# A change to a kernel

A Trainium2 kernel in raw Bass. Each change is traced through the code before it is run; then its result is given, and at the end why.

## The inputs

From the reference program:

~~~python
kernel_name = 'mk_adj_resnorm_d4_adj_r2_1a0648'
~~~

The reference program's inputs, by name, type and shape:

~~~text
x: float32 [3327, 64]
adj: float32 [3327, 3327]
L0_gnn_weights: float32 [4, 64, 64]
L0_gnn_bias: float32 [64]
L1_gnn_t: float32 [1]
L1_gnn_B: float32 [64, 64]
L1_gnn_W1: float32 [65, 128]
L1_gnn_b1: float32 [128]
L1_gnn_W2: float32 [128, 64]
L1_gnn_b2: float32 [64]
L2_gnn_weight: float32 [64, 64]
L2_gnn_bias: float32 [64]
L3_gnn_weight: float32 [64, 64]
L3_gnn_bias: float32 [64]
~~~

## The kernel

This version passes the check below. Parts that the changes do not touch are left out, as marked.

~~~python
import struct
from contextlib import ExitStack
import concourse.bass as bass
from concourse import mybir
F32 = mybir.dt.float32
BF16 = mybir.dt.bfloat16
U16 = mybir.dt.uint16
I32 = mybir.dt.int32
ALU = mybir.AluOpType
ACT = mybir.ActivationFunctionType
AX_X = mybir.AxisListType.X
P = 128
N = 3327
D = 64
NB = (N + P - 1) // P
NP = NB * P
HB = NB // 2
EPS = 1e-5
CHUNKS = [(0, 4), (4, 3), (7, 3), (10, 3)]
NC = len(CHUNKS)
PAIRS = NB // 2
assert sum(c for _, c in CHUNKS) == HB and NB % 2 == 0
CUT = 100
UNIT = 128
DIAG = 128
MASK_BIAS = float(UNIT * CUT - UNIT * DIAG)
UNSCALE = 2.0 ** 27
NEAR = 0.5
ROOT = 1.39459825
MID = -0.04442543
FAR = 1.32681359 ** 2
C3 = -0.40685946
TANH_CLIP = 1.0 - 1e-5
MIN_NORM = 1e-15
SMALL = 0.0625
SERIES = [1 / 11, 1 / 9, 1 / 7, 1 / 5, 1 / 3, 1.0]
COLS = {}
# ... lines 38 to 42 left out
NCONST = _at
SLOT = NB * P
STEP6 = 4
SLOTS6 = 8
FULL6 = NB // STEP6
REST6 = NB - FULL6 * STEP6
ON_POOL = [jb % 2 == 0 for jb in range(NB)]
NF = D + 3
KA, KB = 2 * D, D + 16
RING = 4
QUARTER = P // 4
S_RING = HB
AHEAD6 = 6
LN_STEPS = 11
ROOT_AT = (1, 21)
FIN_ALL = 13
RS_RING = 6
def rs_buf(s):
    return s % RS_RING
def rs_gap(s):
    return RS_RING if s >= RS_RING else next(d for d in range(1, HB + 1) if (s - d) % HB % RS_RING == s)
def bf16_parts(v):
    parts = []
    for _ in range(3):
# ... lines 67 to 71 left out
ROOT_PARTS = bf16_parts(struct.unpack("<f", struct.pack("<f", ROOT))[0])
def gnn_kernel(nc, a_blocks, xt, wcat, consts, tri, out):
    with ExitStack() as ctx:
        def sb(name, shape, dt=F32):
            return ctx.enter_context(nc.sbuf_tensor(name, shape, dt))
        def sem(name):
            return ctx.enter_context(nc.semaphore(name))
        slots = sb("slots", [P, HB * SLOT])
        REGION = NB * D
        work = sb("work", [P, 5 * REGION])
        cst = sb("cst", [P, NCONST])
        tri_sb = sb("tri_sb", [P, 3, P], BF16)
        stats = sb("stats", [P, NB, 6])
        small = sb("small", [P, 8, NB])
# ... lines 86 to 88 left out
        banks = ctx.enter_context(nc.psum_tensor("banks", [P, 8, 512], F32))
        hbias = cols[:, 9:10]
        def const(name, rows=P):
            a, b = COLS[name]
            return cst[0:rows, a:b]
# ... lines 94 to 96 left out
        xt_sb = slots[0:D + 1, (HB - 1) * SLOT:HB * SLOT]
        def words(a, n):
            return work[:, a:a + n]
        def region(n):
            return words((n + 1) * REGION, REGION)
        def halves(n):
            return region(n).rearrange("p (h w) -> p h w", h=2)
        def rows(n, h, s0, cnt):
            return halves(n)[:, h, s0 * D:(s0 + cnt) * D]
        def blocks(n):
            return region(n).rearrange("p (b c) -> p b c", c=D)
        doubled = words(0, REGION).rearrange("p (j c) -> p j c", c=D)
        wcat_sb = work[0:D + 1, 0:4 * D]
        u_all = words(REGION, 4 * REGION).rearrange("p (u b c) -> p u b c", u=4, c=D)
        XW3, XW2, XW1, XW0 = 0, 1, 2, 3
        X1, X2 = 1, 3
        yt_w = (512, 384)
        yt = [words(REGION + 512 * n, yt_w[n]) for n in range(2)]
        assert all(cnt * P <= yt_w[c % 2] for c, (_, cnt) in enumerate(CHUNKS))
        rsp = words(REGION + sum(yt_w), RS_RING * P).rearrange("p (b i) -> p b i", i=P)
        zx = words(0, 512).rearrange("p (b c) -> p b c", c=P)
        zxt = words(512, 512)
        ht = words(1024, 512)
        SPL_W = 3 * D // 2
        seven, ten = CHUNKS[2][0], CHUNKS[3][0]
        spl_at = {0: 3 * REGION, HB: 2 * REGION - seven * SPL_W, HB + seven: 3 * REGION + HB * SPL_W, HB + ten: 0}
        assert REGION + 512 + yt_w[1] + seven * SPL_W <= 2 * REGION and (HB + ten - seven) * SPL_W <= REGION
        assert sum(yt_w) + RS_RING * P <= REGION
        def split_of(j, cnt=1):
            first = max(b for b in spl_at if b <= j)
            return words(spl_at[first] + (j - first) * SPL_W, cnt * SPL_W).bitcast(BF16).rearrange("p (j c) -> p j c", c=3 * D)
        at = (HB - ten) * SPL_W
# ... lines 129 to 134 left out
        nf = words(0, NB * (D + 1)).rearrange("p (b c) -> p b c", c=D + 1)
        at = NB * (D + 1)
        v3 = words(at, REGION).rearrange("p (b c) -> p b c", c=D)
# ... lines 138 to 140 left out
        agg_flat = words(at + 512, 4 * D)
        tmp6 = words(at + 768, 4 * D).rearrange("p (b c) -> p b c", c=D)
        aggt = words(at + 1024, 2 * P)
        parts = words(at + 1280, 128).bitcast(BF16)[:, 0:NB * 9].rearrange("p (b c) -> p b c", c=9)
        ex = words(at + 1408, 512)
        assert at + 1920 <= (X2 + 1) * REGION
        x3 = blocks(X2)
        t8 = SLOTS6 * SLOT
        ua, ub, va, vb = (slots[0:k, t8 + n * SLOT // 2:t8 + (n + 1) * SLOT // 2].bitcast(BF16)
                          for n, k in enumerate((KA, KB, KA, KB)))
        nat_w = (KA + KB) // 2 * NB
        nu, nv = (slots[:, t8 + 2 * SLOT + n * nat_w:t8 + 2 * SLOT + (n + 1) * nat_w].bitcast(BF16)
                  .rearrange("p (b c) -> p b c", c=KA + KB) for n in range(2))
        assert 2 * nat_w <= 2 * SLOT
        st = [slots[:, t8 + 2 * SLOT + 512 * n:t8 + 2 * SLOT + 512 * (n + 1)] for n in range(S_RING)]
        sq = [slots[:, t8 + 4 * SLOT + 512 * n:t8 + 4 * SLOT + 512 * (n + 1)] for n in range(2)]
        assert 512 * S_RING <= 2 * SLOT
# ... lines 158 to 177 left out
        ln_c = sem("norm_chain")
        ve = sem("variance_ready")
# ... lines 180 to 191 left out
        nat = sem("features_ready")
        ft_t = sem("features_turned")
        ft_c = sem("features_copied")
        g_done = sem("forms_done")
        q_done = sem("squares_done")
        t_rdy = sem("weights_before_a")
        sd_rdy = sem("s_ready_vector")
# ... lines 199 to 204 left out
        e6, b6, z6, t6, c6, o6, y6 = (sem(f"ball_{n}") for n in (
            "sum_in_sbuf", "sum_turned", "agg_ready", "agg_turned", "turned_in_sbuf", "out", "out_read"))
        a_used = sem("pass5_chunk_used")
        th = sem("act_result_ready")
        vr = sem("act_input_ready")
        fin = sem("final_chain")
        stored = sem("stored")
        block = ctx.enter_context(nc.Block())
        @block.sync
        def _(sp):
            sp.dma_start(xt_sb, xt).then_inc(x_ld, 16)
            sp.dma_start(wcat_sb, wcat).then_inc(x_ld, 16)
            sp.dma_start(cst[:, :], consts).then_inc(c_ld, 16)
            sp.dma_start(tri_sb[:, :, :], tri).then_inc(c_ld, 16)
            for s in range(HB):
                if s == HB - 1:
                    sp.wait_ge(u_ps, NB)
                sp.dma_start(a_flat[:, s], a_blocks[HB + s]).then_inc(ld[s], 16)
            for c, (s0, cnt) in enumerate(CHUNKS):
                for s in range(s0, s0 + cnt):
                    sp.wait_ge(prod, c + 1)
                    sp.wait_ge(rs_sum, s + 1)
                    sp.dma_start(a_flat[:, s], a_blocks[s]).then_inc(ld[s], 16)
            with sp.Fori(2, 5) as g:
                for c, (s0, cnt) in enumerate(CHUNKS):
                    for s in range(s0, s0 + cnt):
                        sp.wait_ge(prod, g * (2 * NC) + (c + 1 - 2 * NC))
                        sp.wait_ge(rs_sum, HB + s + 1)
                        sp.dma_start(a_flat[:, s], a_blocks[((g + 1) % 2) * HB + s]).then_inc(ld[s], 16)
            for c, (s0, cnt) in enumerate(CHUNKS):
                for s in range(s0, s0 + cnt):
                    sp.wait_ge(ci, 2 * NB * (c + 1))
                    sp.dma_start(a_flat[:, s], a_blocks[s]).then_inc(ld[s], 16)
            wide = slots[:, 0:SLOTS6 * SLOT].rearrange("p (t w) -> p t w", t=2)
            with sp.Fori(2, FULL6) as t:
                sp.wait_ge(a_used, t - 1)
                src = a_blocks[0:FULL6 * STEP6].rearrange("(t b) p w -> t p b w", b=STEP6)
                sp.dma_start(wide[:, t % 2].rearrange("p (b w) -> p b w", b=STEP6), src[t]).then_inc(ld6, 16)
                sp.wait_ge(ld6, 16 * t - 16)
                sp.sem_inc(arrived, 1)
            sp.wait_ge(a_used, FULL6 - 1)
            sp.dma_start(a_flat[:, 0:REST6, :] if FULL6 % 2 == 0 else a_flat[:, STEP6:STEP6 + REST6, :],
                         a_blocks[FULL6 * STEP6:NB].rearrange("b p w -> p b w")).then_inc(ld6, 16)
            sp.wait_ge(ld6, 16 * (FULL6 - 1))
            sp.sem_inc(arrived, 1)
            sp.wait_ge(fin, FIN_ALL)
            full = N // P
            sp.dma_start(out[0:full * P].rearrange("(b p) c -> p b c", p=P), v3[:, 0:full, :]).then_inc(stored, 16)
            sp.dma_start(out[full * P:N], v3[0:N - full * P, full, :]).then_inc(stored, 16)
            sp.wait_ge(stored, 32)
        def a6(par, jb, cnt):
            return a_slot[:, par * STEP6:par * STEP6 + cnt, jb, :]
        def split(ap, cnt):
            return ap[:, 0:cnt * P].rearrange("p (b i) -> p b i", i=P)
        def over_chunks(eng, body):
            body(0, 0, STEP6, True, STEP6)
            with eng.Fori(0, FULL6 // 2 - 1) as pair:
                body(pair * 2 + 1, 1, STEP6, False, STEP6)
                body(pair * 2 + 2, 0, STEP6, False, STEP6)
            body(FULL6 - 1, 1, STEP6, False, REST6)
            body(FULL6, 0, REST6, False, 0)
        def form_bank(par, jb):
            return 4 + (par * NB + jb) % RING
        @block.gpsimd
        def _(pool):
            with pool.Fori(0, 6) as g:
                for s in range(HB):
                    pool.wait_ge(ld[s], 16 * g + 16)
                    pool.sem_inc(arrived, 1)
            pool.wait_ge(fl_i, 1)
            fast = pool.value_load(flag_i[0:1, 0:1], min_val=0, max_val=1)
            def weighted(t, par, cnt, first, nxt):
                for jb in range(NB):
                    if not ON_POOL[jb]:
                        continue
                    pool.wait_ge(arrived, t + (6 * HB - 1))
                    pool.wait_ge(t_rdy, t * NB + (RING + jb + 1))
                    s = split(st[jb % S_RING], cnt)
                    nc.gpsimd.tensor_tensor(s, s, a6(par, jb, cnt), ALU.mult).then_inc(sp_rdy, 1)
            with pool.If(fast != 0):
                over_chunks(pool, weighted)
            with pool.Else():
                pool.wait_ge(fl_i, 1)
        @block.tensor
        def _(pe):
# ... lines 290 to 326 left out
            def chunks_ready(signal, base):
                return {0: (signal, base + NC)} | {HB + s0: (signal, base + (NC + 1 + c)) for c, (s0, _) in enumerate(CHUNKS)}
            def last_chunk(c):
                return (c - 1) % NC
# ... lines 331 to 436 left out
            def aggregate(par, cnt, jb, s):
                side = jb % 2
                pe.matmul(banks[side * D:(side + 1) * D, par, 0:cnt * P], nf[:, jb, 0:D], s[:, 0:cnt * P],
                          start=(jb < 2), stop=(jb >= NB - 2))
            def last_column(cnt, jb, s):
                q = jb % 4
                pe.matmul(banks[q * QUARTER:(q + 1) * QUARTER, 3, 0:cnt * P], nf[:, jb, D + 1 - QUARTER:D + 1],
                          s[:, 0:cnt * P], start=(jb < 4), stop=(jb >= NB - 4)).then_inc(s_used, 1)
# ... lines 445 to 452 left out
            def turn6(t, cnt):
                pe.wait_ge(z6, t + 1)
                for i in range(cnt // 2):
                    last = pe.transpose(banks[:, 2, i * P:(i + 1) * P], agg_flat[:, i * P:(i + 1) * P], ident)
                last.then_inc(t6, 1)
# ... lines 458 to 463 left out
            def chunk_of(v, t, w):
                if isinstance(t, int):
                    return v[:, t * STEP6 * P:t * STEP6 * P + w]
                return v[:, 0:FULL6 * STEP6 * P].rearrange("p (t w) -> p t w", t=FULL6)[:, t, :]
            def forms(t, par, cnt, jb):
                pe.wait_ge(t_rdy, t * NB + (jb + 1))
                o = banks[:, form_bank(par, jb), 0:cnt * P]
                pe.matmul(o, ua[:, jb * P:(jb + 1) * P], chunk_of(va, t, cnt * P), start=True, stop=False)
                pe.matmul(o, ub[:, jb * P:(jb + 1) * P], chunk_of(vb, t, cnt * P), start=False, stop=True)\
                    .then_inc(g_done, 1)
            def near(t, par, cnt, first, nxt):
                for jb in range(NB):
                    if jb + AHEAD6 < NB:
                        forms(t, par, cnt, jb + AHEAD6)
                    elif nxt:
                        forms(t + 1, 1 - par, nxt, jb + AHEAD6 - NB)
                    if not first:
                        if jb == 5:
                            back6(t - 1, STEP6)
                        if jb == 12:
                            turn6(t - 1, STEP6)
                        if jb == 16:
                            out6(t - 1, STEP6)
                    if jb == 0:
                        pe.wait_ge(e6, t + 1)
                    done = sum(ON_POOL[:jb + 1])
                    if ON_POOL[jb]:
                        pe.wait_ge(sp_rdy, t * sum(ON_POOL) + done)
                    else:
                        pe.wait_ge(sd_rdy, t * (NB - sum(ON_POOL)) + (jb + 1 - done))
                    aggregate(par, cnt, jb, st[jb % S_RING])
                    if jb % 4 == 3 or jb == NB - 1:
                        if jb == 3:
                            pe.wait_ge(e6, t + 2)
                        for b in range(jb // 4 * 4, jb + 1):
                            last_column(cnt, b, st[b % S_RING])
            with pe.If(fast != 0):
                pe.wait_ge(nat, 1)
                turned = 0
                for src, off, k in ((nu, 0, KA), (nu, KA, KB), (nv, 0, KA), (nv, KA, KB)):
                    for b0 in range(0, NB, 8):
                        pe.wait_ge(ft_c, turned + 1)
                        for b in range(b0, min(b0 + 8, NB)):
                            last = pe.transpose(banks[0:k, 4 + turned % RING, :].bitcast(BF16)[:, (b - b0) * P:(b - b0 + 1) * P],
                                                src[:, b, off:off + k], tri_sb[:, 2, :])
                        last.then_inc(ft_t, 1)
                        turned += 1
                pe.wait_ge(ft_c, RING + turned)
                for jb in range(AHEAD6):
                    forms(0, 0, STEP6, jb)
                over_chunks(pe, near)
            with pe.Else():
                turned = 0
                for rnd in range(3):
                    pe.wait_ge(nat, rnd + 1)
                    for b0 in range(0, NB, 4):
                        pe.wait_ge(ft_c, turned + 1)
                        for b in range(b0, min(b0 + 4, NB)):
                            last = pe.transpose(banks[0:NF, 4 + turned % RING, (b - b0) * P:(b - b0 + 1) * P],
                                                gu[:, b, :], ident)
                        last.then_inc(ft_t, 1)
                        turned += 1
                pe.wait_ge(ft_c, RING + turned)
                def general(t, par, cnt, first, nxt):
                    for jb in range(NB):
                        pe.wait_ge(t_rdy, t * NB + (jb + RING))
                        for b, v in ((4, vt), (5, vt2)):
                            ins = pe.matmul(banks[:, b, 0:cnt * P], ut[:, jb * P:(jb + 1) * P], chunk_of(v, t, cnt * P),
                                            start=True, stop=True)
                        ins.then_inc(g_done, 1)
                        if not first:
                            if jb == 5:
# ... lines 536 to 550 left out
        def _(act):
# ... lines 552 to 560 left out
            def root(nb):
                act.activation(small[:, 3, 0:nb], small[:, 2, 0:nb], ACT.Sqrt).then_inc(rt, 1)
# ... lines 563 to 576 left out
            def tanh4(m, c):
                w = CHUNKS[c][1] * P
                act.wait_ge(h4, m + 1)
                act.activation(ht[:, 0:w], banks[:, 5, 0:w], ACT.Tanh, bias=hbias).then_inc(a4, 1)
# ... lines 581 to 601 left out
            with act.Fori(0, 2) as k:
                for c in range(NC):
                    for i in range(NB):
# ... lines 605 to 611 left out
                        if c == ROOT_AT[0] and i == ROOT_AT[1]:
                            with act.If(k != 0):
                                act.wait_ge(ve, 4 * NC + 1)
                                root(HB)
            sums5(2 * NC - 1, NC - 1)
            act.wait_ge(ve, 4 * NC + 2)
            root(HB)
            act.wait_ge(fl_i, 1)
            fast = act.value_load(flag_i[0:1, 0:1], min_val=0, max_val=1)
            def sums6(t, par, cnt):
                act.wait_ge(s_used, t * NB + (S_RING + NB))
                act.wait_ge(b6, t + 1)
                act.copy(ot[:, 0:cnt * P], banks[:, par, 0:cnt * P])
                act.copy(ex[:, 0:cnt * P], banks[:, 3, 0:cnt * P]).then_inc(e6, 1)
            def turned6(t, cnt):
                act.wait_ge(t6, t + 1)
                act.copy(aggt[:, 0:cnt // 2 * P], banks[:, 2, 0:cnt // 2 * P]).then_inc(c6, 1)
            def squares(t, par, cnt, first, nxt):
                for jb in range(NB):
                    w = cnt * P
                    act.wait_ge(g_done, t * NB + (jb + 1))
                    act.wait_ge(t_rdy, t * NB + (jb + RING - 1))
                    act.activation(sq[jb % 2][:, 0:w], banks[:, form_bank(par, jb), 0:w], ACT.Square,
                                   bias=cols[:, 10:11]).then_inc(q_done, 1)
                    if not first and jb == AHEAD6:
                        sums6(t - 1, 1 - par, STEP6)
                    if not first and jb == 19:
                        turned6(t - 1, STEP6)
            with act.If(fast != 0):
                turned = 0
                for dst, k in ((ua, KA), (ub, KB), (va, KA), (vb, KB)):
                    for b0 in range(0, NB, 8):
                        if turned % 2 == 0:
                            w = min(8, NB - b0) * P
                            act.wait_ge(ft_t, turned + 1)
                            act.wait_ge(ft_c, turned + RING)
                            act.copy(dst[:, b0 * P:b0 * P + w], banks[0:k, 4 + turned % RING, :].bitcast(BF16)[:, 0:w])\
                                .then_inc(ft_c, 1)
                        turned += 1
                over_chunks(act, squares)
            with act.Else():
                turned = 0
                for dst in (ut, vt, vt2):
                    for b0 in range(0, NB, 4):
                        w = min(4, NB - b0) * P
                        act.wait_ge(ft_t, turned + 1)
                        act.copy(dst[:, b0 * P:b0 * P + w], banks[0:NF, 4 + turned % RING, 0:w]).then_inc(ft_c, 1)
                        turned += 1
                def general(t, par, cnt, first, nxt):
                    with act.Fori(0, NB) as jb:
                        w = cnt * P
                        it = t * NB + jb
                        act.wait_ge(gv, 2 * it + 1)
                        act.activation(gen[3][:, 0:w], gen[2][:, 0:w], ACT.Sqrt).then_inc(ga, 1)
                        act.wait_ge(gv, 2 * it + 2)
                        act.activation(gen[5][:, 0:w], gen[4][:, 0:w], ACT.Ln, bias=1.0, scale=1.0)
# ... lines 668 to 675 left out
                            with act.Else():
                                act.wait_ge(fl_i, 1)
                over_chunks(act, general)
            sums6(FULL6, FULL6 % 2, REST6)
            turned6(FULL6, REST6)
            act.wait_ge(vr, 1)
            act.activation(small[:, 1, :], small[:, 0, :], ACT.Sqrt).then_inc(th, 1)
            act.wait_ge(vr, 2)
            act.activation(small[:, 5, :], small[:, 4, :], ACT.Tanh).then_inc(th, 1)
            act.wait_ge(ve, 4 * NC + 3)
            root(NB)
        @block.vector
        def _(dve):
            linked = [0]
            def chain(ins):
                linked[0] += 1
                ins.then_inc(link, 1)
                dve.wait_ge(link, linked[0])
            for s, n in ((u_sb, 1), (y_rdy, 2), (bk, 2), (freed, 2), (c4, 1), (a4, 1), (y4, 2), (c_done, 3), (w_rdy, RING),
# ... lines 695 to 710 left out
            def natural(c):
                return banks[:, 2 + c % 2, 0:CHUNKS[c][1] * D]
            def pass0(n, k, c):
                dve.wait_ge(bk, n + 3)
                o = rows(XW2, (k + 1) % 2, *CHUNKS[c])
                dve.scalar_tensor_tensor(o, natural(c), 2.0, o, ALU.mult, ALU.add).then_inc(freed, 1)
# ... lines 717 to 735 left out
            def norm(*args):
                for _ in norm_parts(*args):
                    pass
            def norm_parts(y, x, base, nb, roots):
                n = [0]
                def step(ins):
                    n[0] += 1
                    ins.then_inc(ln_c, 1)
                    dve.wait_ge(ln_c, base + n[0])
                def col(i):
                    return stats[:, 0:nb, i]
                mean, dif, var, std, rec = (small[:, i, 0:nb] for i in (0, 1, 2, 3, 4))
                dve.tensor_tensor(mean, col(1), col(4), ALU.add)
                dve.tensor_tensor(dif, col(1), col(4), ALU.subtract)
                step(dve.tensor_tensor(var, col(2), col(5), ALU.add))
                step(dve.tensor_scalar(mean, mean, 0.5, None, ALU.mult))
                step(dve.tensor_tensor(dif, dif, dif, ALU.mult))
                step(dve.scalar_tensor_tensor(var, dif, D / 4.0, var, ALU.mult, ALU.add))
                step(dve.tensor_scalar(var, var, 0.25 / D, EPS / 4, ALU.mult, ALU.add))
                dve.sem_inc(ve, 1)
                yield
                step(dve.tensor_tensor(x, y, mean.unsqueeze(2).to_broadcast([P, nb, D]), ALU.subtract))
                yield
                dve.wait_ge(rt, roots + 1)
                step(dve.reciprocal(rec, std))
                step(dve.tensor_tensor(rec, rec, var, ALU.mult))
                step(dve.tensor_tensor(std, std, rec, ALU.add))
                step(dve.reciprocal(rec, std))
                yield
                step(dve.tensor_tensor(x, x, rec.unsqueeze(2).to_broadcast([P, nb, D]), ALU.mult))
                assert n[0] == LN_STEPS
            def stats_of(ap, s0, cnt):
                for s in range(s0, s0 + cnt):
                    last = dve.bn_stats(stats[:, s, :], ap[:, (s - s0) * D:(s - s0 + 1) * D])
                return last
            def by_block(ap):
                return ap.rearrange("p (s c) -> p s c", c=D)
# ... lines 773 to 835 left out
            def squares_of(h, first, n, buf):
                b = h * HB + first
                chain(dve.tensor_tensor(by_block(buf), x3[:, b:b + n, :], x3[:, b:b + n, :], ALU.mult))
                chain(dve.tensor_reduce(nrm[:, b:b + n], by_block(buf), AX_X, ALU.add))
# ... lines 840 to 901 left out
            def factors():
                chain(dve.tensor_tensor(g1, g1, beta, ALU.mult))
                chain(dve.tensor_scalar(g1, g1, cols[:, 4:5], None, ALU.mult))
                chain(dve.tensor_tensor(bg1, bb, g1, ALU.mult))
            def some(t, cnt, ap, width):
                if isinstance(t, int):
                    return ap[:, t * STEP6 * width:(t * STEP6 + cnt) * width]
                return ap[:, 0:FULL6 * STEP6 * width].rearrange("p (t w) -> p t w", t=FULL6)[:, t, :]
            GATHER = 7
            def gather6(t, cnt):
                n = [0]
                def step(ins):
                    n[0] += 1
                    ins.then_inc(gl, 1)
                    dve.wait_ge(gl, t * GATHER + n[0])
                x = by_block(some(t, cnt, region(X2), D))
                o = banks[:, 2, 0:cnt * (D + 1)].rearrange("p (b c) -> p b c", c=D + 1)
                tmp, e = tmp6[:, 0:cnt, :], cols[:, 4:4 + cnt]
                dve.wait_ge(b6, t + 2)
                step(dve.tensor_tensor(tmp, o[:, :, 0:D], x, ALU.mult))
                step(dve.tensor_reduce(e, tmp, AX_X, ALU.add))
                step(dve.scalar_tensor_tensor(e, e, -2.0, o[:, :, D], ALU.mult, ALU.add))
                step(dve.tensor_tensor(e, e, some(t, cnt, g1, 1), ALU.mult))
                step(dve.tensor_tensor(tmp, x, e.unsqueeze(2).to_broadcast([P, cnt, D]), ALU.mult))
                step(dve.tensor_tensor(agg[:, 0:cnt, :], o[:, :, 0:D],
                                       some(t, cnt, bg1, 1).unsqueeze(2).to_broadcast([P, cnt, D]), ALU.mult))
                step(dve.tensor_tensor(agg[:, 0:cnt, :], agg[:, 0:cnt, :], tmp, ALU.subtract))
                dve.sem_inc(z6, 1)
                assert n[0] == GATHER
            def read6(t, cnt):
                dve.wait_ge(o6, t + 1)
                dve.tensor_tensor(by_block(some(t, cnt, words(NB * (D + 1), REGION), D)), by_block(banks[:, 2, 0:cnt * D]),
                                  const("lb3").unsqueeze(1).to_broadcast([P, cnt, D]), ALU.add).then_inc(y6, 1)
            def near(t, par, cnt, first, nxt):
                def times_a(jb):
                    s = split(st[jb % S_RING], cnt)
                    dve.wait_ge(arrived, t + (6 * HB - 1))
                    dve.wait_ge(t_rdy, t * NB + (RING + jb + 1))
                    dve.tensor_tensor(s, s, a6(par, jb, cnt), ALU.mult).then_inc(sd_rdy, 1)
                for jb in range(NB):
                    w = cnt * P
                    dve.wait_ge(q_done, t * NB + (jb + 1))
                    dve.wait_ge(s_used, t * NB + (jb + 1))
                    dve.scalar_tensor_tensor(st[jb % S_RING][:, 0:w], sq[jb % 2][:, 0:w], FAR,
                                             banks[:, form_bank(par, jb), 0:w], ALU.add, ALU.mult).then_inc(t_rdy, 1)
                    if jb and not ON_POOL[jb - 1]:
                        times_a(jb - 1)
                    if jb == NB - 1 and not ON_POOL[jb]:
                        times_a(jb)
                    if not first:
                        if jb == 3:
                            dve.wait_ge(sd_rdy, t * (NB - sum(ON_POOL)))
                            dve.wait_ge(sp_rdy, t * sum(ON_POOL))
                            dve.sem_inc(a_used, 1)
                        if jb == 12:
                            gather6(t - 1, STEP6)
                        if jb == 23:
                            read6(t - 1, STEP6)
            with dve.If(fast != 0):
                saved = linked[0]
                xb = nf[:, :, 0:D]
                chain(dve.tensor_copy(nu[:, :, 0:D], xb))
                dve.tensor_copy(nu[:, :, D:2 * D], nu[:, :, 0:D])
                chain(dve.tensor_tensor(nu[:, :, KA:KA + D], xb, nu[:, :, 0:D], ALU.subtract))
                dve.tensor_scalar(nv[:, :, 0:D], nu[:, :, 0:D], -2.0, None, ALU.mult)
                dve.tensor_scalar(nv[:, :, D:2 * D], nu[:, :, KA:KA + D], -2.0, None, ALU.mult)
                dve.tensor_scalar(nv[:, :, KA:KA + D], nu[:, :, 0:D], -2.0, None, ALU.mult)
                r = tmp6.rearrange("p b c -> p (b c)")[:, 0:NB]
                for at_, src in ((0, nb_), (3, beta)):
                    chain(dve.tensor_copy(parts[:, :, at_], src))
                    chain(dve.tensor_tensor(r, src, parts[:, :, at_], ALU.subtract))
                    chain(dve.tensor_copy(parts[:, :, at_ + 1], r))
                    chain(dve.tensor_tensor(parts[:, :, at_ + 2], r, parts[:, :, at_ + 1], ALU.subtract))
                chain(dve.tensor_copy(parts[:, :, 6:9], parts[:, :, 0:3]))
                ex = KA + D
                for i, (a, b) in enumerate(((0, 0), (0, 1), (1, 0), (1, 1), (0, 2), (2, 0))):
                    dve.tensor_copy(nu[:, :, ex + i:ex + i + 7:6], parts[:, :, a:a + 4:3])
                    dve.tensor_copy(nv[:, :, ex + i:ex + i + 7:6], parts[:, :, 3 + b:3 + b + 4:3])
                dve.memset(nu[:, :, ex + 12:ex + 15], 1.0)
                dve.memset(nu[:, :, ex + 15:ex + 16], 0.0)
                for i, part in enumerate(ROOT_PARTS):
                    dve.memset(nv[:, :, ex + 12 + i:ex + 13 + i], -part)
                dve.memset(nv[:, :, ex + 15:ex + 16], 0.0).then_inc(nat, 1)
                factors()
                turned = 0
                for dst, k in ((ua, KA), (ub, KB), (va, KA), (vb, KB)):
                    for b0 in range(0, NB, 8):
                        if turned % 2 == 1:
                            w = min(8, NB - b0) * P
                            dve.wait_ge(ft_t, turned + 1)
                            dve.wait_ge(ft_c, turned + RING)
                            dve.tensor_copy(dst[:, b0 * P:b0 * P + w], banks[0:k, 4 + turned % RING, :].bitcast(BF16)[:, 0:w])\
                                .then_inc(ft_c, 1)
                        turned += 1
                over_chunks(dve, near)
                linked[0], saved = saved, linked[0]
            with dve.Else():
                NT = (NB + 3) // 4
                chain(dve.memset(gu[:, :, D + 1:D + 3], 1.0))
                chain(dve.tensor_copy(gu[:, :, 0:D], x3))
                dve.tensor_copy(gu[:, :, D], nrm).then_inc(nat, 1)
                dve.wait_ge(ft_c, RING + NT)
                chain(dve.memset(gu[:, :, D + 2:D + 3], 0.0))
                chain(dve.memset(gu[:, :, D:D + 1], 1.0))
                dve.tensor_scalar(gu[:, :, 0:D], x3, -2.0, None, ALU.mult)
                dve.tensor_copy(gu[:, :, D + 1], nrm).then_inc(nat, 1)
                dve.wait_ge(ft_c, RING + 2 * NT)
                chain(dve.memset(gu[:, :, D + 1:D + 2], 1.0))
                dve.tensor_copy(gu[:, :, D], nrm).then_inc(nat, 1)
                factors()
                KG = 26
# ... lines 1013 to 1017 left out
                        def step(ins):
                            n[0] += 1
                            ins.then_inc(gc, 1)
                            dve.wait_ge(gc, it * KG + n[0])
# ... lines 1022 to 1061 left out
                            with dve.Else():
                                dve.wait_ge(fl_i, 1)
                over_chunks(dve, general)
            gather6(FULL6, REST6)
            read6(FULL6, REST6)
            nf_ = [0]
            def fstep(ins):
                nf_[0] += 1
                ins.then_inc(fin, 1)
                dve.wait_ge(fin, nf_[0])
            dve.wait_ge(y6, FULL6 + 1)
            sqo = nf[:, :, 0:D]
            ss, root, rec, vn, tanh = (small[:, i, :] for i in (0, 1, 2, 4, 5))
            fstep(dve.tensor_tensor(sqo, v3, v3, ALU.mult))
            fstep(dve.tensor_reduce(ss, sqo, AX_X, ALU.add))
            dve.sem_inc(vr, 1)
            dve.wait_ge(th, 1)
            fstep(dve.tensor_scalar(root, root, MIN_NORM, None, ALU.max))
            fstep(dve.reciprocal(rec, root))
            fstep(dve.tensor_tensor(rec, rec, ss, ALU.mult))
            fstep(dve.tensor_tensor(vn, rec, root, ALU.add))
            fstep(dve.tensor_scalar(vn, vn, 0.5, MIN_NORM, ALU.mult, ALU.max))
            dve.sem_inc(vr, 1)
            fstep(dve.reciprocal(rec, vn))
            dve.wait_ge(th, 2)
            fstep(dve.tensor_tensor(rec, rec, tanh, ALU.mult))
            fstep(dve.tensor_tensor(v3, v3, rec.unsqueeze(2).to_broadcast([P, NB, D]), ALU.mult))
            fstep(dve.tensor_tensor(v3, v3, x3, ALU.add))
            fstep(stats_of(words(NB * (D + 1), REGION), 0, NB))
            norm(v3, v3, (4 * NC + 2) * LN_STEPS, NB, 4 * NC + 2)
            dve.sem_inc(fin, 1)
            assert nf_[0] + 1 == FIN_ALL
def kernel(**inputs):
    import numpy as np
    import ml_dtypes
    import concourse.bacc as _bacc
    from concourse import mybir as _mybir
    from concourse.bass_utils import run_bass_kernel_spmd as _run
    g = {k: np.ascontiguousarray(v) for k, v in inputs.items()}
    f32 = np.float32
    adj = np.zeros((NP, NP), f32)
    adj[:N, :N] = g["adj"]
    a_blocks = np.ascontiguousarray(adj.reshape(NB, P, NB, P).transpose(0, 3, 2, 1)).reshape(NB, P, NB * P)
    xt = np.zeros((D + 1, NP), f32)
    xt[:D, :N] = g["x"].T
    xt[D] = 1.0
    w = g["L0_gnn_weights"]
    wcat = np.zeros((D + 1, 4 * D), f32)
    for i, k in enumerate((3, 2, 1, 0)):
        wcat[:D, i * D:(i + 1) * D] = w[k]
    wcat[D, 3 * D:] = g["L0_gnn_bias"]
    consts = np.zeros((P, NCONST), f32)
    def put(name, a, row=0, col=0):
        first = COLS[name][0] + col
        consts[row:row + a.shape[0], first:first + a.shape[1]] = a
    put("ident", np.eye(P, dtype=f32))
    for half in (0, D):
        put("lw3", g["L3_gnn_weight"], half, half)
    put("sel", (np.arange(P) % QUARTER == QUARTER - 1).astype(f32)[:, None])
    for half in (0, D):
        put("fold", np.eye(D, dtype=f32), half)
        put("bt", g["L1_gnn_B"].T, half)
        put("lw2", g["L2_gnn_weight"], half)
    put("qb", g["L1_gnn_B"].T)
    put("qb", np.eye(D, dtype=f32), D)
    put("w1", g["L1_gnn_W1"][:D], D)
    put("w2", g["L1_gnn_W2"])
    for name, key in (("b2", "L1_gnn_b2"), ("lb2", "L2_gnn_bias"), ("lb3", "L3_gnn_bias")):
        put(name, np.repeat(g[key][None], P, 0))
    put("tcol", np.repeat(g["L1_gnn_t"][None], P, 0))
    put("w1t", g["L1_gnn_W1"][D][:, None])
    put("b1", g["L1_gnn_b1"][:, None])
    put("valid", (np.arange(P) < N - (NB - 1) * P).astype(f32)[:, None])
    put("one", np.ones((P, 1), f32))
    k, j = np.indices((P, P))
    t0 = np.where(k > j, -UNIT, 0) + np.where(k == j, UNIT * DIAG, 0)
    t1 = -UNIT - t0
    tri = np.stack([t0, t1, np.eye(P)], 1).astype(ml_dtypes.bfloat16)
    nc = _bacc.Bacc("TRN2", target_bir_lowering=False, num_devices=1)
    arrays = {"a_blocks": a_blocks, "xt": xt, "wcat": wcat, "consts": consts, "tri": tri}
    args = [nc.dram_tensor(n, a.shape, _mybir.dt.from_np(a.dtype), kind="ExternalInput").ap() for n, a in arrays.items()]
    args.append(nc.dram_tensor("out", (N, D), _mybir.dt.float32, kind="ExternalOutput").ap())
    gnn_kernel(nc, *args)
    r = _run(nc, [arrays], core_ids=[0])
    return r.results[0]["out"]
~~~

## The check

Each version is built for the chip and then run in the instruction-level simulator with its race detector on. The run must end, and the outputs must be finite and agree with the reference within bounds. A version can fail by a data race, a semaphore race, a deadlock, NaN or inf, wrong values, a read of memory that it has not written, or a refusal by the build. The simulator fills memory that was never written with NaN and refuses most reads of bytes that still belong to an earlier tile.

## Change 1, to the kernel above

~~~diff
--- before.py
+++ after.py
@@ -16,7 +16,7 @@
 NP = NB * P
 HB = NB // 2
 EPS = 1e-5
-CHUNKS = [(0, 4), (4, 3), (7, 3), (10, 3)]
+CHUNKS = [(0, 3), (3, 4), (7, 3), (10, 3)]
 NC = len(CHUNKS)
 PAIRS = NB // 2
 assert sum(c for _, c in CHUNKS) == HB and NB % 2 == 0
@@ -49,13 +49,16 @@
 ON_POOL = [jb % 2 == 0 for jb in range(NB)]
 NF = D + 3
 KA, KB = 2 * D, D + 16
+HALF_NAT = KB + D
 RING = 4
 QUARTER = P // 4
+EARLY_CHUNK = FULL6 - 1
 S_RING = HB
 AHEAD6 = 6
 LN_STEPS = 11
 ROOT_AT = (1, 21)
-FIN_ALL = 13
+FIN_STEPS = 12
+EARLY = (FULL6 - 2) * STEP6
 RS_RING = 6
 def rs_buf(s):
     return s % RS_RING
@@ -110,9 +113,8 @@
         u_all = words(REGION, 4 * REGION).rearrange("p (u b c) -> p u b c", u=4, c=D)
         XW3, XW2, XW1, XW0 = 0, 1, 2, 3
         X1, X2 = 1, 3
-        yt_w = (512, 384)
-        yt = [words(REGION + 512 * n, yt_w[n]) for n in range(2)]
-        assert all(cnt * P <= yt_w[c % 2] for c, (_, cnt) in enumerate(CHUNKS))
+        yt_w = [max(cnt for _, cnt in CHUNKS[n::2]) * P for n in range(2)]
+        yt = [words(REGION, yt_w[0]), words(REGION + yt_w[0], yt_w[1])]
         rsp = words(REGION + sum(yt_w), RS_RING * P).rearrange("p (b i) -> p b i", i=P)
         zx = words(0, 512).rearrange("p (b c) -> p b c", c=P)
         zxt = words(512, 512)
@@ -120,7 +122,7 @@
         SPL_W = 3 * D // 2
         seven, ten = CHUNKS[2][0], CHUNKS[3][0]
         spl_at = {0: 3 * REGION, HB: 2 * REGION - seven * SPL_W, HB + seven: 3 * REGION + HB * SPL_W, HB + ten: 0}
-        assert REGION + 512 + yt_w[1] + seven * SPL_W <= 2 * REGION and (HB + ten - seven) * SPL_W <= REGION
+        assert REGION + sum(yt_w) + seven * SPL_W <= 2 * REGION and (HB + ten - seven) * SPL_W <= REGION
         assert sum(yt_w) + RS_RING * P <= REGION
         def split_of(j, cnt=1):
             first = max(b for b in spl_at if b <= j)
@@ -141,17 +143,21 @@
         agg_flat = words(at + 512, 4 * D)
         tmp6 = words(at + 768, 4 * D).rearrange("p (b c) -> p b c", c=D)
         aggt = words(at + 1024, 2 * P)
-        parts = words(at + 1280, 128).bitcast(BF16)[:, 0:NB * 9].rearrange("p (b c) -> p b c", c=9)
-        ex = words(at + 1408, 512)
-        assert at + 1920 <= (X2 + 1) * REGION
+        parts = words(at + 1280, NB * 6).bitcast(BF16).rearrange("p (b c) -> p b c", c=12)
+        ex = words(at + 1440, 512)
+        assert 1280 + NB * 6 <= 1440 and at + 1952 <= (X2 + 1) * REGION
         x3 = blocks(X2)
+        SQUARES_AT = at + 1952
+        assert SQUARES_AT + EARLY * D <= (X2 + 1) * REGION
         t8 = SLOTS6 * SLOT
         ua, ub, va, vb = (slots[0:k, t8 + n * SLOT // 2:t8 + (n + 1) * SLOT // 2].bitcast(BF16)
                           for n, k in enumerate((KA, KB, KA, KB)))
-        nat_w = (KA + KB) // 2 * NB
-        nu, nv = (slots[:, t8 + 2 * SLOT + n * nat_w:t8 + 2 * SLOT + (n + 1) * nat_w].bitcast(BF16)
-                  .rearrange("p (b c) -> p b c", c=KA + KB) for n in range(2))
-        assert 2 * nat_w <= 2 * SLOT
+        nat_w = NB * HALF_NAT
+        natural_f = slots[:, t8 + 2 * SLOT:t8 + 2 * SLOT + nat_w].bitcast(BF16).rearrange("p (b u c) -> p b u c", u=2, c=HALF_NAT)
+        nu, nv = natural_f[:, :, 0, :], natural_f[:, :, 1, :]
+        tiles5 = ((va, nu, 0, KA, -2.0), (ub, nu, D, KB, 1.0), (ua, nv, 0, KA, 1.0), (vb, nv, D, KB, -2.0))
+        turns5 = [(b0, tile) for b0 in range(0, NB, 8) for tile in tiles5]
+        assert nat_w <= 2 * SLOT
         st = [slots[:, t8 + 2 * SLOT + 512 * n:t8 + 2 * SLOT + 512 * (n + 1)] for n in range(S_RING)]
         sq = [slots[:, t8 + 4 * SLOT + 512 * n:t8 + 4 * SLOT + 512 * (n + 1)] for n in range(2)]
         assert 512 * S_RING <= 2 * SLOT
@@ -192,6 +198,7 @@
         nat = sem("features_ready")
         ft_t = sem("features_turned")
         ft_c = sem("features_copied")
+        ft_v = sem("features_copied_vector")
         g_done = sem("forms_done")
         q_done = sem("squares_done")
         t_rdy = sem("weights_before_a")
@@ -247,11 +254,13 @@
                          a_blocks[FULL6 * STEP6:NB].rearrange("b p w -> p b w")).then_inc(ld6, 16)
             sp.wait_ge(ld6, 16 * (FULL6 - 1))
             sp.sem_inc(arrived, 1)
-            sp.wait_ge(fin, FIN_ALL)
-            full = N // P
-            sp.dma_start(out[0:full * P].rearrange("(b p) c -> p b c", p=P), v3[:, 0:full, :]).then_inc(stored, 16)
-            sp.dma_start(out[full * P:N], v3[0:N - full * P, full, :]).then_inc(stored, 16)
-            sp.wait_ge(stored, 32)
+            by_rows = out[0:(NB - 1) * P].rearrange("(b p) c -> p b c", p=P)
+            sp.wait_ge(fin, FIN_STEPS)
+            sp.dma_start(by_rows[:, 0:EARLY, :], v3[:, 0:EARLY, :]).then_inc(stored, 16)
+            sp.wait_ge(fin, 2 * FIN_STEPS)
+            sp.dma_start(by_rows[:, EARLY:, :], v3[:, EARLY:NB - 1, :]).then_inc(stored, 16)
+            sp.dma_start(out[(NB - 1) * P:N], v3[0:N - (NB - 1) * P, NB - 1, :]).then_inc(stored, 16)
+            sp.wait_ge(stored, 48)
         def a6(par, jb, cnt):
             return a_slot[:, par * STEP6:par * STEP6 + cnt, jb, :]
         def split(ap, cnt):
@@ -263,6 +272,8 @@
                 body(pair * 2 + 2, 0, STEP6, False, STEP6)
             body(FULL6 - 1, 1, STEP6, False, REST6)
             body(FULL6, 0, REST6, False, 0)
+        def is_early(t):
+            return isinstance(t, int) and t == EARLY_CHUNK
         def form_bank(par, jb):
             return 4 + (par * NB + jb) % RING
         @block.gpsimd
@@ -499,16 +510,15 @@
                             last_column(cnt, b, st[b % S_RING])
             with pe.If(fast != 0):
                 pe.wait_ge(nat, 1)
-                turned = 0
-                for src, off, k in ((nu, 0, KA), (nu, KA, KB), (nv, 0, KA), (nv, KA, KB)):
-                    for b0 in range(0, NB, 8):
-                        pe.wait_ge(ft_c, turned + 1)
-                        for b in range(b0, min(b0 + 8, NB)):
-                            last = pe.transpose(banks[0:k, 4 + turned % RING, :].bitcast(BF16)[:, (b - b0) * P:(b - b0 + 1) * P],
-                                                src[:, b, off:off + k], tri_sb[:, 2, :])
-                        last.then_inc(ft_t, 1)
-                        turned += 1
-                pe.wait_ge(ft_c, RING + turned)
+                for n, (b0, (_, src, off, k, _)) in enumerate(turns5):
+                    if n >= 4:
+                        pe.wait_ge(*((ft_c, RING + n // 2 - 1) if n % 2 == 0 else (ft_v, n // 2 - 1)))
+                    for b in range(b0, min(b0 + 8, NB)):
+                        last = pe.transpose(banks[0:k, n % 4, :].bitcast(BF16)[:, (b - b0) * P:(b - b0 + 1) * P],
+                                            src[:, b, off:off + k], tri_sb[:, 2, :])
+                    last.then_inc(ft_t, 1)
+                pe.wait_ge(ft_c, RING + len(turns5) // 2)
+                pe.wait_ge(ft_v, len(turns5) // 2)
                 for jb in range(AHEAD6):
                     forms(0, 0, STEP6, jb)
                 over_chunks(pe, near)
@@ -626,7 +636,17 @@
             def turned6(t, cnt):
                 act.wait_ge(t6, t + 1)
                 act.copy(aggt[:, 0:cnt // 2 * P], banks[:, 2, 0:cnt // 2 * P]).then_inc(c6, 1)
+            def final_acts(nth, nb):
+                act.wait_ge(vr, 2 * nth + 1)
+                act.activation(small[:, 1, 0:nb], small[:, 0, 0:nb], ACT.Sqrt).then_inc(th, 1)
+                yield
+                act.wait_ge(vr, 2 * nth + 2)
+                act.activation(small[:, 5, 0:nb], small[:, 4, 0:nb], ACT.Tanh).then_inc(th, 1)
+                yield
+                act.wait_ge(ve, 4 * NC + (3 + nth))
+                root(nb)
             def squares(t, par, cnt, first, nxt):
+                early = final_acts(0, EARLY)
                 for jb in range(NB):
                     w = cnt * P
                     act.wait_ge(g_done, t * NB + (jb + 1))
@@ -637,17 +657,14 @@
                         sums6(t - 1, 1 - par, STEP6)
                     if not first and jb == 19:
                         turned6(t - 1, STEP6)
+                    if is_early(t) and jb in (7, 9, 20):
+                        next(early, None)
             with act.If(fast != 0):
-                turned = 0
-                for dst, k in ((ua, KA), (ub, KB), (va, KA), (vb, KB)):
-                    for b0 in range(0, NB, 8):
-                        if turned % 2 == 0:
-                            w = min(8, NB - b0) * P
-                            act.wait_ge(ft_t, turned + 1)
-                            act.wait_ge(ft_c, turned + RING)
-                            act.copy(dst[:, b0 * P:b0 * P + w], banks[0:k, 4 + turned % RING, :].bitcast(BF16)[:, 0:w])\
-                                .then_inc(ft_c, 1)
-                        turned += 1
+                for n, (b0, (dst, _, _, k, factor)) in enumerate(turns5):
+                    if n % 2 == 0:
+                        w = min(8, NB - b0) * P
+                        act.wait_ge(ft_t, n + 1)
+                        act.mul(dst[:, b0 * P:b0 * P + w], banks[0:k, n % 4, :].bitcast(BF16)[:, 0:w], factor).then_inc(ft_c, 1)
                 over_chunks(act, squares)
             with act.Else():
                 turned = 0
@@ -676,14 +693,12 @@
                             with act.Else():
                                 act.wait_ge(fl_i, 1)
                 over_chunks(act, general)
+                for _ in final_acts(0, EARLY):
+                    pass
             sums6(FULL6, FULL6 % 2, REST6)
             turned6(FULL6, REST6)
-            act.wait_ge(vr, 1)
-            act.activation(small[:, 1, :], small[:, 0, :], ACT.Sqrt).then_inc(th, 1)
-            act.wait_ge(vr, 2)
-            act.activation(small[:, 5, :], small[:, 4, :], ACT.Tanh).then_inc(th, 1)
-            act.wait_ge(ve, 4 * NC + 3)
-            root(NB)
+            for _ in final_acts(1, NB - EARLY):
+                pass
         @block.vector
         def _(dve):
             linked = [0]
@@ -932,7 +947,43 @@
                 dve.wait_ge(o6, t + 1)
                 dve.tensor_tensor(by_block(some(t, cnt, words(NB * (D + 1), REGION), D)), by_block(banks[:, 2, 0:cnt * D]),
                                   const("lb3").unsqueeze(1).to_broadcast([P, cnt, D]), ALU.add).then_inc(y6, 1)
+            def final_parts(b0, nb, nth, transformed):
+                n = [nth * FIN_STEPS]
+                def step(ins):
+                    n[0] += 1
+                    ins.then_inc(fin, 1)
+                    dve.wait_ge(fin, n[0])
+                ss, root, rec, vn, tanh = (small[:, i, 0:nb] for i in (0, 1, 2, 4, 5))
+                v, x = v3[:, b0:b0 + nb, :], x3[:, b0:b0 + nb, :]
+                v_flat = words(NB * (D + 1) + b0 * D, nb * D)
+                dve.wait_ge(y6, transformed)
+                sqo = by_block(words(SQUARES_AT, nb * D))
+                step(dve.tensor_tensor(sqo, v, v, ALU.mult))
+                yield
+                step(dve.tensor_reduce(ss, sqo, AX_X, ALU.add))
+                dve.sem_inc(vr, 1)
+                yield
+                dve.wait_ge(th, 2 * nth + 1)
+                step(dve.tensor_scalar(root, root, MIN_NORM, None, ALU.max))
+                step(dve.reciprocal(rec, root))
+                step(dve.tensor_tensor(rec, rec, ss, ALU.mult))
+                step(dve.tensor_tensor(vn, rec, root, ALU.add))
+                step(dve.tensor_scalar(vn, vn, 0.5, MIN_NORM, ALU.mult, ALU.max))
+                dve.sem_inc(vr, 1)
+                yield
+                step(dve.reciprocal(rec, vn))
+                dve.wait_ge(th, 2 * nth + 2)
+                step(dve.tensor_tensor(rec, rec, tanh, ALU.mult))
+                step(dve.tensor_tensor(v, v, rec.unsqueeze(2).to_broadcast([P, nb, D]), ALU.mult))
+                yield
+                step(dve.tensor_tensor(v, v, x, ALU.add))
+                yield
+                step(stats_of(v_flat, 0, nb))
+                yield
+                yield from norm_parts(v, v, (4 * NC + 2 + nth) * LN_STEPS, nb, 4 * NC + 2 + nth)
+                dve.sem_inc(fin, FIN_STEPS * (nth + 1) - n[0])
             def near(t, par, cnt, first, nxt):
+                early = final_parts(0, EARLY, 0, FULL6 - 2)
                 def times_a(jb):
                     s = split(st[jb % S_RING], cnt)
                     dve.wait_ge(arrived, t + (6 * HB - 1))
@@ -957,42 +1008,40 @@
                             gather6(t - 1, STEP6)
                         if jb == 23:
                             read6(t - 1, STEP6)
+                    if is_early(t) and jb in (4, 6, 8, 10, 14, 16, 18, 20, 22, 24):
+                        next(early, None)
+                if is_early(t):
+                    assert next(early, None) is None
             with dve.If(fast != 0):
                 saved = linked[0]
                 xb = nf[:, :, 0:D]
                 chain(dve.tensor_copy(nu[:, :, 0:D], xb))
+                dve.tensor_copy(nv[:, :, 0:D], nu[:, :, 0:D])
                 dve.tensor_copy(nu[:, :, D:2 * D], nu[:, :, 0:D])
-                chain(dve.tensor_tensor(nu[:, :, KA:KA + D], xb, nu[:, :, 0:D], ALU.subtract))
-                dve.tensor_scalar(nv[:, :, 0:D], nu[:, :, 0:D], -2.0, None, ALU.mult)
-                dve.tensor_scalar(nv[:, :, D:2 * D], nu[:, :, KA:KA + D], -2.0, None, ALU.mult)
-                dve.tensor_scalar(nv[:, :, KA:KA + D], nu[:, :, 0:D], -2.0, None, ALU.mult)
+                chain(dve.tensor_tensor(nv[:, :, D:2 * D], xb, nu[:, :, 0:D], ALU.subtract))
                 r = tmp6.rearrange("p b c -> p (b c)")[:, 0:NB]
                 for at_, src in ((0, nb_), (3, beta)):
                     chain(dve.tensor_copy(parts[:, :, at_], src))
                     chain(dve.tensor_tensor(r, src, parts[:, :, at_], ALU.subtract))
                     chain(dve.tensor_copy(parts[:, :, at_ + 1], r))
                     chain(dve.tensor_tensor(parts[:, :, at_ + 2], r, parts[:, :, at_ + 1], ALU.subtract))
-                chain(dve.tensor_copy(parts[:, :, 6:9], parts[:, :, 0:3]))
-                ex = KA + D
+                dve.tensor_scalar(parts[:, :, 6:9], parts[:, :, 3:6], -0.5, None, ALU.mult)
+                chain(dve.tensor_scalar(parts[:, :, 9:12], parts[:, :, 0:3], -0.5, None, ALU.mult))
                 for i, (a, b) in enumerate(((0, 0), (0, 1), (1, 0), (1, 1), (0, 2), (2, 0))):
-                    dve.tensor_copy(nu[:, :, ex + i:ex + i + 7:6], parts[:, :, a:a + 4:3])
-                    dve.tensor_copy(nv[:, :, ex + i:ex + i + 7:6], parts[:, :, 3 + b:3 + b + 4:3])
-                dve.memset(nu[:, :, ex + 12:ex + 15], 1.0)
-                dve.memset(nu[:, :, ex + 15:ex + 16], 0.0)
+                    dve.tensor_copy(nu[:, :, KA + i:KA + i + 7:6], parts[:, :, a:a + 4:3])
+                    dve.tensor_copy(nv[:, :, KA + i:KA + i + 7:6], parts[:, :, 6 + b:6 + b + 4:3])
+                dve.memset(nu[:, :, KA + 12:KA + 15], 1.0)
+                dve.memset(nu[:, :, KA + 15:KA + 16], 0.0)
                 for i, part in enumerate(ROOT_PARTS):
-                    dve.memset(nv[:, :, ex + 12 + i:ex + 13 + i], -part)
-                dve.memset(nv[:, :, ex + 15:ex + 16], 0.0).then_inc(nat, 1)
+                    dve.memset(nv[:, :, KA + 12 + i:KA + 13 + i], part / 2)
+                dve.memset(nv[:, :, KA + 15:KA + 16], 0.0).then_inc(nat, 1)
+                for n, (b0, (dst, _, _, k, factor)) in enumerate(turns5):
+                    if n % 2 == 1:
+                        w = min(8, NB - b0) * P
+                        dve.wait_ge(ft_t, n + 1)
+                        dve.tensor_scalar(dst[:, b0 * P:b0 * P + w], banks[0:k, n % 4, :].bitcast(BF16)[:, 0:w],
+                                          factor, None, ALU.mult).then_inc(ft_v, 1)
                 factors()
-                turned = 0
-                for dst, k in ((ua, KA), (ub, KB), (va, KA), (vb, KB)):
-                    for b0 in range(0, NB, 8):
-                        if turned % 2 == 1:
-                            w = min(8, NB - b0) * P
-                            dve.wait_ge(ft_t, turned + 1)
-                            dve.wait_ge(ft_c, turned + RING)
-                            dve.tensor_copy(dst[:, b0 * P:b0 * P + w], banks[0:k, 4 + turned % RING, :].bitcast(BF16)[:, 0:w])\
-                                .then_inc(ft_c, 1)
-                        turned += 1
                 over_chunks(dve, near)
                 linked[0], saved = saved, linked[0]
             with dve.Else():
@@ -1062,35 +1111,12 @@
                             with dve.Else():
                                 dve.wait_ge(fl_i, 1)
                 over_chunks(dve, general)
+                for _ in final_parts(0, EARLY, 0, FULL6 - 2):
+                    pass
             gather6(FULL6, REST6)
             read6(FULL6, REST6)
-            nf_ = [0]
-            def fstep(ins):
-                nf_[0] += 1
-                ins.then_inc(fin, 1)
-                dve.wait_ge(fin, nf_[0])
-            dve.wait_ge(y6, FULL6 + 1)
-            sqo = nf[:, :, 0:D]
-            ss, root, rec, vn, tanh = (small[:, i, :] for i in (0, 1, 2, 4, 5))
-            fstep(dve.tensor_tensor(sqo, v3, v3, ALU.mult))
-            fstep(dve.tensor_reduce(ss, sqo, AX_X, ALU.add))
-            dve.sem_inc(vr, 1)
-            dve.wait_ge(th, 1)
-            fstep(dve.tensor_scalar(root, root, MIN_NORM, None, ALU.max))
-            fstep(dve.reciprocal(rec, root))
-            fstep(dve.tensor_tensor(rec, rec, ss, ALU.mult))
-            fstep(dve.tensor_tensor(vn, rec, root, ALU.add))
-            fstep(dve.tensor_scalar(vn, vn, 0.5, MIN_NORM, ALU.mult, ALU.max))
-            dve.sem_inc(vr, 1)
-            fstep(dve.reciprocal(rec, vn))
-            dve.wait_ge(th, 2)
-            fstep(dve.tensor_tensor(rec, rec, tanh, ALU.mult))
-            fstep(dve.tensor_tensor(v3, v3, rec.unsqueeze(2).to_broadcast([P, NB, D]), ALU.mult))
-            fstep(dve.tensor_tensor(v3, v3, x3, ALU.add))
-            fstep(stats_of(words(NB * (D + 1), REGION), 0, NB))
-            norm(v3, v3, (4 * NC + 2) * LN_STEPS, NB, 4 * NC + 2)
-            dve.sem_inc(fin, 1)
-            assert nf_[0] + 1 == FIN_ALL
+            for _ in final_parts(EARLY, NB - EARLY, 1, FULL6 + 1):
+                pass
 def kernel(**inputs):
     import numpy as np
     import ml_dtypes
~~~

### Trace

1. Hunks in order.
   - CHUNKS becomes (0,3),(3,4),(7,3),(10,3).
   - New constants are HALF_NAT, EARLY_CHUNK, FIN_STEPS = 12 and EARLY. FIN_ALL goes.
   - `yt_w` is computed from CHUNKS.
   - `parts` grows to 12 columns, `ex` moves, SQUARES_AT is new.
   - `nu`/`nv` become 144 wide, with `tiles5` and `turns5`; semaphore `ft_v` is added.
   - SP stores the output in three DMAs, gated by `fin`.
   - PE turns features in banks 0-3. ACT and DVE copy them with a factor.
   - The final stage becomes the generators `final_acts` and `final_parts`: one run early inside chunk 5, one at the end.

2. Sizes. NB = 26, HB = 13, REGION = 1664, FULL6 = 6, REST6 = 2, EARLY = 16, EARLY_CHUNK = 5. `yt_w` = [384, 512], sum 896, as before. 896 + 6*128 = 1664 <= REGION holds. 896 + 7*96 = 1568 also fits. `ht` holds 512, the widest chunk. `seven` and `ten` are unchanged. The bodies of the pass products are partly left out and are not guessed at.

3. Does the feature algebra survive? `va` = -2(hi, hi), `ua` = (hi, lo), `ub` = (hi, extras), `vb` = -2(lo, extras). The product is -2(hi·hi + lo·hi + hi·lo), the same three terms. Extras: `parts[6:9]` is -0.5 beta and `parts[9:12]` is -0.5 nb, and the factor -2 restores both. The roots `part / 2` become -part. Column KA+15 is zeroed on both sides, so columns 0..143 of both are written before `nat`. Closed.

4. Spaces. `parts` takes 26*6 = 156 words, and 1280 + 156 = 1436 <= 1440. `nat_w` = 26*144 = 3744 <= 6656. SQUARES_AT is bounded by its assert below x3 (`region(3)`, word 6656). If `at` is 1690 + 1664 = 3354, as the hidden lines suggest, the squares lie at 5306..6330. `nf` can no longer hold the squares because PE still reads it in `aggregate`, so the move is needed.

5. Turns: `turns5` has 16 entries. n = 0..3 use banks 0..3 with no wait other than `nat`. n = 4 waits `ft_c >= RING + 1`, ACT's copy of n = 0. n = 5 waits `ft_v >= 1`, DVE's copy of n = 1. n = 15 waits `ft_v >= 6`, which is n = 11, the same bank 3. At the end PE waits RING + 8 and 8, all copies done, before forms and before aggregation into banks 0 and 1. The initial RING of `ft_c` sits in a preset list partly left out; the general branch's `RING + turned` agrees with it. What last read banks 0-3 in pass 5 is in left-out lines.

6. Are the bf16 reads of PSUM legal? ACT and VectorE may read PSUM at any dtype, and outputs go to SBUF. The transpose writes 128 columns per block, an even count starting on a word, which lands correctly. `st` overlays `nu`, but its first write waits `q_done`, which follows forms, which follow the turns. No fault here.

7. Can the interleave in chunk 5 deadlock? `final_parts` yields after squares, reduce, vn, scaled v, add, stats, then three times in `norm_parts`: nine yields and an end. The ten `next` calls at jb 4,6,8,10,14,16,18,20,22,24 consume them all.
   - jb 6 raises `vr` to 1. ACT's Sqrt at its jb 7 waits for that, and DVE's jb 8 waits `th >= 1`.
   - ACT's jb 7 square needs `t_rdy` 26t + 10, given by DVE's jb 5.
   - jb 8 raises `vr` to 2. ACT's Tanh at jb 9 follows, and DVE's jb 10 waits `th >= 2`.
   - jb 18 raises `ve` to 4*NC+3. ACT's root at jb 20 follows, and DVE's jb 22 waits `rt`.

   Each wait's producer comes earlier in its own stream, so no cycle.

8. Does `y6 >= FULL6 - 2` = 4 cover the early blocks? `read6(t - 1)` at jb 23 of chunks 1..4 gives four increments, for output chunks 0..3, blocks 0..15. That is exactly EARLY. In the late run the wait is 7, covering `read6(FULL6, REST6)`. `th` waits 3 and 4, `vr` 3 and 4, and `ve` 4*NC+4 follow consistently; `norm_parts` has 5 + 1 + 4 + 1 = 11 steps, so its bases agree.

9. Now `fin`. The old code counted 12 `fstep` calls and then, after `norm`, `dve.sem_inc(fin, 1)`; the assert tied 12 + 1 to FIN_ALL = 13, so SP's store waited for the normalised v3. Counting the new steps: square 1, reduce 2, max 3, reciprocal 4, product 5, sum 6, scale 7, reciprocal 8, tanh product 9, v scaled 10, v + x 11, `step(stats_of(v_flat, 0, nb))` 12.

10. Does the tail still add an increment? `dve.sem_inc(fin, FIN_STEPS * (nth + 1) - n[0])` with nth = 0 is 12 - 12 = 0. With nth = 1, n starts at 12 and ends at 24, so 24 - 24 = 0. No increment comes after the norm in either half. The value a builder gives to an increment of 0 is not stated by the Trainium skill; even read as one, it would come after the waited value was already reached.

11. What does SP do then? `sp.wait_ge(fin, FIN_STEPS)` is met at 12, when bn_stats completes at jb 16 of chunk 5. SP then issues `dma_start(by_rows[:, 0:EARLY, :], v3[:, 0:EARLY, :])`. At jb 20 DVE executes `step(dve.tensor_tensor(x, y, mean..., ALU.subtract))` with x = y = v3[:, 0:16], and at jb 24 the multiply by `rec`. Both write the bytes the DMA reads. Is there any DVE wait on `stored`? None in the printed lines: only SP waits on it, at 48. The norm's own steps increment `ln_c`, which SP never reads.

12. Could SP be held elsewhere long enough? Before the store it waits `ld6 >= 16*(FULL6-1)` and issues an `arrived` increment; both concern input chunks and order nothing after the norm. For the second half, `fin >= 24` is likewise reached at the late stats, and the norm writes v3[:, 16:26] at once, against two DMAs. The overlap is unordered on every schedule, and SP is likely to be idle at that wait.

13. Ranking. The missing order between the v3 reads by the stores and the norm's in-place writes is certain in both halves; values stored before normalisation would follow from the same cause, but a race detector should meet the access pair first. A refusal of the zero increment at build is possible but rests on unseen behaviour. The forecast is a data race on v3 in SBUF.

Verdict before the run: it fails with a data race (chance of passing: 4 in 100).

### Result

The version failed with a data race.

~~~text
RaceCondition: Single-core race (core 0)
WRITE(work) without proper synchronization with prior op READ(work) that updates stored to 16, but this WRITE only waited on stored >= 0. The prior op is SDMA packets on HWDGE queue of SP (qSPDynamicHW) engines 0,1,2,3,4,5,6,7,8,9,10,11,12,13,14,15 (#87 on engine 0).
Prior Instruction I-307 :  SP DMACopy wait:S[final_chain]>=12 out=[dt.float32@out_set:[[64, 128], [8192, 16], [1, 64]]] in=[dt.float32@work_set+1690:[[8320, 128], [64, 16], [1, 64]]] queue=qSPDynamicHW mode=Copy oob_is_err=True cce_op=AluOpType.bypass single_packet=False ant_dge_precooked=True  update:S[stored]+=16
Current Instruction I-10375 : DVE TensorTensor out=[dt.float32@work_set+1690:[[8320, 128], [1, 1024]]] in=[dt.float32@work_set+1690:[[8320, 128], [1, 1024]], dt.float32@small_set:[[208, 128], [1, 16], [0, 64]]] op=AluOpType.subtract  update:S[norm_chain]++1
~~~

## Trying a fix

Steps 9 to 11 found it: I-307 is SP's first store, released by `final_chain>=12` at bn_stats, and I-10375 is the norm's subtract on the same bytes from work+1690. `FIN_STEPS` must be 13, counting the increment after each norm, which mends both stores.

~~~diff
--- before.py
+++ after.py
@@ -58,5 +58,5 @@
 LN_STEPS = 11
 ROOT_AT = (1, 21)
-FIN_STEPS = 12
+FIN_STEPS = 13
 EARLY = (FULL6 - 2) * STEP6
 RS_RING = 6
~~~

The halves end their steps at 12 and 25, and each tail then adds 1 after the norm's last waited multiply. SP therefore waits for 13 and 26. The late half starts at 13, so its own waits, 14 to 25, still agree, and its writes from block 16 on miss the first store. The remaining risk is a fault after the old stop, such as a left-out value sharing `small` rows 0 to 5. Chance of passing: 89 in 100.

The patched version passed the check.

The run confirms that the cure holds: with `FIN_STEPS = 13` the tail adds 1 after each norm and SP waits for 13 and 26. The first store gives up only its overlap with the norm, which was the fault, and the early split stays. The sharing of `small` that the forecast guessed at from left-out lines did not show in this check. The patched version was not run on a chip.

## Why change 1 failed

A store that waits for a count may be released only by one that is reached after the last in-place write of what it reads, unless the write itself first waits for the store. The rule comes from the code and the message; the Trainium skill's page "DMA: Bandwidth & Descriptors" adds that a DMA's semaphore wait is made by the issuing sequencer before dispatch, and that the DMA engines themselves wait on none, so only the count that SP waits for holds the store back.

Before the change, a separate `dve.sem_inc(fin, 1)` after `norm`, with `FIN_ALL = 13`, protected the stores.

A chip would be harmed (not run): the store is released with values not yet normalised.

The trace in hindsight. The forecast before the run was right, and by the real cause. Steps 9 to 11 decided it, and they hold.

The result settles that the zero increment did not stop the build; the patched version has the same tail line, but it now comes to 1 in each half. The base 1690 of `v3` is confirmed; `at` = 3354 in step 4 still leans on left-out lines, as do the pass products in step 2 and the earlier readers of banks 0-3 in step 5. That SP is "likely to be idle" in step 12 was a guess the verdict did not need. The race in the second half was not shown by the failing run, and the one changed constant mends both halves together.

To carry over. When a hand-counted semaphore total replaces a separate last increment, count the increments up to the waited value and check that the final in-place write of the stored tile comes before it. Evaluate any computed increment, since it can come to zero.
